# A change to a kernel

A Trainium2 kernel in Tile. Each change is traced through the code before it is run; then its result is given, and at the end why.

## The inputs

From the reference program:

~~~python
kernel_name = 'mk_gnn_ffn_d1_gnn_r8_8d9202'
~~~

The reference program's inputs, by name, type and shape:

~~~text
x: float32 [6250, 256]
src: int32 [206250]
dst: int32 [206250]
L0_gnn_W: float32 [256, 256]
L0_gnn_b: float32 [256]
L0_gnn_prelu_a: float32 [256]
L0_ffn_Wr: float32 [256, 8]
L0_ffn_br: float32 [8]
L0_ffn_W1: float32 [8, 256, 512]
L0_ffn_b1: float32 [8, 512]
L0_ffn_W2: float32 [8, 512, 256]
L0_ffn_b2: float32 [8, 256]
L0_ffn_gamma: float32 [256]
L0_ffn_beta: float32 [256]
~~~

## The kernel

This version passes the check below. Parts that the changes do not touch are left out, as marked.

~~~python
import itertools
import math
from contextlib import ExitStack
import concourse.bass as bass
import concourse.tile as tile
from concourse import mybir
from concourse.bass import ds
from concourse.masks import make_identity
from concourse._compat import with_exitstack
F32 = mybir.dt.float32
BF16 = mybir.dt.bfloat16
F32R = mybir.dt.float32r
F16 = mybir.dt.float16
I32 = mybir.dt.int32
I16 = mybir.dt.int16
AF = mybir.ActivationFunctionType
OP = mybir.AluOpType
AX = mybir.AxisListType
# ... lines 19 to 21 left out
P = 128
FAR = 16383
LN_EPS = 1e-5
# ... lines 25 to 29 left out
def gnn_moe_kernel(
    ctx: ExitStack,
    tc: tile.TileContext,
    x: bass.AP,
    src: bass.AP,
    dst: bass.AP,
    gnn_w: bass.AP,
    gnn_b: bass.AP,
    prelu_a: bass.AP,
    wr: bass.AP,
    br: bass.AP,
    w1: bass.AP,
    b1: bass.AP,
    w2: bass.AP,
    b2: bass.AP,
    gamma: bass.AP,
    beta: bass.AP,
    out: bass.AP,
):
    nc = tc.nc
    N, D = x.shape
    (E,) = src.shape
    NE, _, FF = w1.shape
    NT = -(-N // P)
    ND = D // P
    NF = FF // P
    NCH = -(-E // P)
    NSB = -(-NCH // P)
    NPAD = NT * P
    NC = -(-NPAD // (2 * P))
    NPR = NC * P
    PK = 2 * NT
# ... lines 62 to 74 stand in the diff
    GE = GC * P
    NQ = 14
    NGT = (NT - 4) * QT // (NQ + QT)
    NDT = NT - NGT
    G0 = NDT - 1 - -(-NGT * NQ // QT)
    GM = -(-GC // NQ)
    assert E >= GE and NQ > QT and G0 >= 2
    const = ctx.enter_context(tc.tile_pool(name="const", bufs=1))
    big = ctx.enter_context(tc.tile_pool(name="big", bufs=1))
    main = ExitStack()
    wide = main.enter_context(tc.tile_pool(name="wide", bufs=1))
    ap = main.enter_context(tc.tile_pool(name="ap", bufs=1))
    slots = main.enter_context(tc.tile_pool(name="slots", bufs=1))
    op2 = main.enter_context(tc.tile_pool(name="oh", bufs=2))
    dram = ctx.enter_context(tc.tile_pool(name="dram", bufs=1, space=bass.MemoryType.DRAM))
    def rows_of(i):
        return min(P, N - i * P)
    def node_rows(i):
        r = rows_of(i)
        return [(0, i * P, r)] + ([(r, 0, P - r)] if r < P else [])
    def bcast_row(pool, v, name, eng):
        t = pool.tile([P, v.shape[0]], F32, name=name)
# ... lines 97 to 109 stand in the diff
    bad_i = big.tile([P, 1], I32, name="bad_i")
    mean2 = big.tile([P, NT], F32, name="mean2")
# ... lines 112 to 118 stand in the diff
    g_first = big.tile([P, NGT], F32, name="g_first")
    g_at = big.tile([P, NGT], I32, name="g_at")
    x1_d = dram.tile([NPAD, D], F32, name="x1_d")
    hp2 = [None] * NB_T
    pk_d = dram.tile([NSB * P * P, 2], F32, name="pk_d")
    ident_r = const.tile([P, P], F32R, name="ident_r")
    ident = ident_r.bitcast(F32)
    ident_b = const.tile([P, P], BF16, name="ident_b")
    iota_f = const.tile([P, P], F32, name="iota_f")
    ones = const.tile([P, P], F32, name="ones")
    acc = const.tile([P, D], F32, name="acc")
    back = const.tile([P, NE], F32, name="back")
    iota2 = wide.tile([P, P, 2], BF16, name="iota2")
    keyT = wide.tile([P, NPR], BF16, name="keyT")
    loT = wide.tile([P, NPR], BF16, name="loT")
    early = ap.tile([P, NT * P], F32, name="early", tag="a1")
    room = [0]
    def in_early(words, dtype):
        room[0] += words
        return early[:, room[0] - words : room[0]].bitcast(dtype)
    hk = []
    def h_room(i):
# ... lines 141 to 149 stand in the diff
    with ExitStack() as ph:
        ep = ph.enter_context(tc.tile_pool(name="ep", bufs=1))
        wp = ph.enter_context(tc.tile_pool(name="wp", bufs=1))
        xt_ = ph.enter_context(tc.tile_pool(name="xt_", bufs=2))
        ps_t = ph.enter_context(tc.tile_pool(name="ps_t", bufs=2, space=bass.MemoryType.PSUM))
        ps_h = ph.enter_context(tc.tile_pool(name="ps_h", bufs=2, space=bass.MemoryType.PSUM))
        ps_k = ph.enter_context(tc.tile_pool(name="ps_k", bufs=1, space=bass.MemoryType.PSUM))
        ps_c = ph.enter_context(tc.tile_pool(name="ps_c", bufs=1, space=bass.MemoryType.PSUM))
        fullb = E // (P * P)
        rest = E - fullb * P * P
        rrows, rcols = rest // P, rest % P
        edges = slots.tile([P, 2, NSB, P], I32, name="edges", tag="s1")
        def load_edges(t, v, pad, eng):
# ... lines 163 to 174 left out
            if rcols:
                eng.dma_start(
                    out=t[rrows : rrows + 1, fullb, :rcols],
                    in_=v[E - rcols : E].rearrange("(o e) -> o e", o=1),
                )
            return t
        xbs, x_two = {}, [None]
        def x_load(i):
            if i % 2 == 0:
                x_two[0] = slots.tile([P, 2, TB, D], F32, name="xb", tag=f"s{2 + i // 2}")
            xb = x_two[0][:, i % 2]
            full = min(TB, N // P - i * TB)
            r0 = i * TB * P
            nc.sync.dma_start(
                out=xb[:, :full, :],
                in_=x[r0 : r0 + full * P, :].rearrange("(t p) d -> p t d", p=P),
            )
            for t in range(full, TB):
# ... lines 193 to 203 stand in the diff
        nc.gpsimd.iota(g_i, pattern=[[1, NW], [NW, P]], base=0, channel_multiplier=0)
        g_h = in_early(NG // 2, F16)
        nc.vector.tensor_copy(g_h, g_i)
        mean_m = ep.tile([P, P], F32, name="mean_m")
        nc.vector.memset(mean_m, 1.0 / D)
        ones_b = ep.tile([P, 1], BF16, name="ones_b")
# ... lines 210 to 217 stand in the diff
        nc.gpsimd.memset(acc, 0.0)
        nc.gpsimd.memset(mean2[:, NT - 1 :], 0.0)
        nc.gpsimd.memset(rstd2[:, NT - 1 :], 0.0)
        gi = ep.tile([P, 2 * NGT + 1], I32, name="gi")
# ... lines 222 to 233 stand in the diff
        g_before = ep.tile([P, NGT], F32, name="g_before")
        nc.vector.tensor_scalar(g_before, gi[:, NGT : 2 * NGT], float(NDT), None, op0=OP.is_lt)
        g_part = ep.tile([P, 1], F32, name="g_part")
        nc.vector.tensor_copy(g_part, gi[:, 2 * NGT :])
# ... lines 238 to 254 stand in the diff
        w_c = w_sb
        for k in range(ND):
            nc.vector.tensor_tensor(w_c[:, k, :], w_sb[:, k, :], pw[:, 0], OP.subtract)
        pcnt = ps_c.tile([P, P], F32, name="pcnt")
        s_f = ep.tile([P, NSB], F32, name="s_f")
        cmps = [in_early(NG // 2, BF16) for _ in range(2)]
        nc.vector.tensor_scalar(
            s_f, dst_r[:, :, 0], 0.5, 1.0 / (2 * WP), op0=OP.add, op1=OP.mult
        )
        for b in range(NSB):
            cmp_ = cmps[b % 2]
            nc.vector.tensor_scalar(cmp_, g_h, s_f[:, b : b + 1], None, op0=OP.is_gt)
            for w in range(NW):
                nc.tensor.matmul(
# ... lines 269 to 277 stand in the diff
        pk = slots.tile([P, NSB, P, 2], F32, name="pk", tag="s0")
        hi_i = pk.bitcast(I32)[:, :, :, 1]
        pk_at = pk_d.rearrange("(b p e) f -> p b (e f)", p=P, e=P)
        for b in (slice(0, NSB // 2), slice(NSB // 2, NSB)):
            nc.vector.tensor_scalar(
                hi_i[:, b, :], src_r[:, b, :], 7, None, op0=OP.arith_shift_right
            )
            nc.vector.scalar_tensor_tensor(
                pk[:, b, :, 0], dst_r[:, b, :], float(NT), hi_i[:, b, :], op0=OP.mult, op1=OP.add
            )
            nc.vector.scalar_tensor_tensor(
                pk[:, b, :, 1], hi_i[:, b, :], float(-P), src_r[:, b, :],
                op0=OP.mult, op1=OP.add,
            )
            nc.sync.dma_start(
# ... lines 293 to 299 stand in the diff
        def h_step(m, between):
            if m < NH:
                nt = min(2, NT - 2 * m)
                pt = ps_t.tile([P, 2, ND, P], F32, name="pt")
                for t in range(nt):
                    i, at = divmod(2 * m + t, TB)
                    for k in range(ND):
                        nc.tensor.transpose(
                            pt[:, t, k, :], xbs[i][:, at, k * P : (k + 1) * P], ident
                        )
                xT = xt_.tile([P, 2, ND, P], F32, name="xT")
                nc.scalar.copy(xT[:, :nt], pt[:, :nt])
                turned[m] = nt, xT
            between()
            if m > 0:
                nt, xT = turned.pop(m - 1)
                p = ps_h.tile([P, 2, D], F32, name="p")
                for t in range(nt):
                    for k in range(ND):
                        nc.tensor.matmul(
# ... lines 320 to 326 stand in the diff
                h_step(m, between)
                n -= 1
            return n == 0
        st = ep.tile([P, NT, 6], F32, name="st")
# ... lines 331 to 337 stand in the diff
        wins, runs = {}, {}
        for w in range(NW):
            wins[w] = in_early(WE, I32)
            nc.gpsimd.indirect_dma_start(
# ... lines 342 to 371 stand in the diff
            if u * HG >= NDT * P // 2:
                return
            s = slice(u * HG, (u + 1) * HG)
            pair = []
            at, room_ = 0, unit().bitcast(BF16)
            for v, m in ((loT, P), (keyT, PK)):
                oh = room_[:, at : at + HG * m].rearrange("p (q m t) -> p q m t", m=m, t=2)
                at += HG * m
                nc.vector.tensor_tensor(
                    oh,
                    iota2[:, :m, :].unsqueeze(1).to_broadcast([P, HG // 2, m, 2]),
                    v[:, s].rearrange("p (q t) -> p q t", t=2).unsqueeze(2)
                    .to_broadcast([P, HG // 2, m, 2]),
                    OP.is_equal,
# ... lines 386 to 392 stand in the diff
            s = slice(w * WP, (w + 1) * WP)
            nc.vector.tensor_tensor(
                key, runs[w][:, :, :, 0], q_n[:, s].unsqueeze(2).to_broadcast([P, WP, P]),
                OP.subtract,
            )
        def turn_keys(w):
            key = kts.pop(w)
            s = slice(w * WP, (w + 1) * WP)
            lo = runs[w].rearrange("p j e f -> p j (e f)").bitcast(BF16)
            lo = lo.rearrange("p j (e f) -> p j e f", f=4)
            pks = [ps_k.tile([P, WP, P], BF16, name=f"pk{i}") for i in range(2)]
            for j in range(WP):
                nc.tensor.transpose(pks[0][:, j, :], key[:, j, :], ident_b)
            for j in range(WP):
                nc.tensor.transpose(pks[1][:, j, :], lo[:, j, :, 3], ident_b)
            for v, pk_ in ((keyT, pks[0]), (loT, pks[1])):
                nc.scalar.copy(
# ... lines 410 to 428 stand in the diff
        search(2)
# ... lines 430 to 502 stand in the diff
        br_bc = bcast_row(const, br, "br_bc", nc.sync)
        wr_sb = const.tile([P, ND, NE], F32, name="wr_sb")
        nc.sync.dma_start(out=wr_sb, in_=wr.rearrange("(k p) e -> p k e", p=P))
        np_ = main.enter_context(tc.tile_pool(name="np", bufs=3))
        sp_ = main.enter_context(tc.tile_pool(name="sp", bufs=2))
        gp = main.enter_context(tc.tile_pool(name="gp", bufs=6))
        og = main.enter_context(tc.tile_pool(name="og", bufs=2))
        ps_g = main.enter_context(tc.tile_pool(name="ps_g", bufs=1, space=bass.MemoryType.PSUM))
        ps_a = main.enter_context(tc.tile_pool(name="ps_a", bufs=4, space=bass.MemoryType.PSUM))
        ps_o = main.enter_context(tc.tile_pool(name="ps_o", bufs=3, space=bass.MemoryType.PSUM))
        BG = 4
        NBG = P // 2 // BG
        NHG = P // 2 // HG
        NBH = HG // BG
        tiles, pouts, xs, x1s = {}, {}, {}, {}
        def counts(n, b):
            if n >= NDT:
# ... lines 520 to 522 left out
            pa = ps_a.tile([P, BG, 2, NT], F32, name="pa")
            for i in range(BG):
                w = n * (P // 2) + b * BG + i
                oh_lo, oh_key = ohs[w // HG]
                q, t = divmod(w % HG, 2)
# ... lines 528 to 531 left out
            nc.scalar.copy(
# ... lines 533 to 535 left out
        def own(n):
            a = tiles[n][:, n, :]
            nc.vector.tensor_tensor(a, a.bitcast(F32), ident, OP.add)
        def sums(n, h0, h1):
            if h0 == 0:
                pouts[n] = ps_o.tile([P, 2, D], F32, name="po")
            for h in range(h0, h1):
                g = (n + 1 + h) % NT
                nc.tensor.matmul(
                    pouts[n].rearrange("p k d -> p (k d)"), tiles[n][:, g, :],
                    hp2[g // TB][:, g % TB].rearrange("p k d -> p (k d)"),
                    start=(h == 0), stop=(h == NT - 1),
                )
        def load(n, name="xs"):
            xs[n] = np_.tile([P, D], F32, name=name, bufs=3 if name == "xs" else 1)
            for p0, r0, r in node_rows(n):
                nc.sync.dma_start(out=xs[n][p0 : p0 + r, :], in_=x[r0 : r0 + r, :])
        def node(n):
# ... lines 554 to 557 left out
            nc.vector.scalar_tensor_tensor(
                x1, x1, dinv[:, n : n + 1], b_bc, op0=OP.mult, op1=OP.add
            )
            low = sp_.tile([P, D], F32, name="low")
            nc.vector.scalar_tensor_tensor(low, x1, 0.0, a_bc, op0=OP.min, op1=OP.mult)
            nc.vector.scalar_tensor_tensor(x1, x1, 0.0, low, op0=OP.max, op1=OP.add)
            nc.vector.tensor_tensor(x1, x1, xs.pop(n), OP.add)
            nc.sync.dma_start(out=x1_d[n * P : (n + 1) * P, :], in_=x1)
        def stat(n):
            x1 = x1s.pop(n)
            st = np_.tile([P, 6], F32, name="st2")
            mv = np_.tile([P, 2], F32, name="mv2")
            nc.vector.bn_stats(st, x1)
            nc.vector.bn_aggr(mv, st)
            r = rows_of(n)
            nc.vector.tensor_copy(mean2[:r, n : n + 1], mv[:r, 0:1])
            rs = rstd2[:, n : n + 1]
            nc.vector.tensor_scalar(rs[:r], mv[:r, 1:2], LN_EPS, None, op0=OP.add)
            nc.scalar.activation(rs[:r], rs[:r], AF.Sqrt)
            nc.vector.reciprocal(rs[:r], rs[:r])
            nc.vector.scalar_tensor_tensor(
                acc[:r], x1[:r], rs[:r], acc[:r], op0=OP.mult, op1=OP.add
            )
        def g_edges(g):
            if g >= NGT:
                return
            for v, t in ((src, g_src), (dst, g_dst)):
                nc.gpsimd.indirect_dma_start(
                    out=t[:, g, :], out_offset=None, in_=v.rearrange("(e o) -> e o", o=1),
                    in_offset=bass.IndirectOffsetOnAxis(ap=g_at[:, g : g + 1], axis=0),
                )
        def g_less(g):
            if g >= NGT:
                return
            nc.vector.scalar_tensor_tensor(
# ... lines 593 to 624 stand in the diff
                if j < NGT * GC:
                    g_rows[j] = gp.tile([P, 2 * D], F32R, name="rows")
                    nc.gpsimd.indirect_dma_start(
                        out=g_rows[j], out_offset=None, in_=hl_d,
                        in_offset=bass.IndirectOffsetOnAxis(
                            ap=g_src[:, j // GC, j % GC : j % GC + 1], axis=0
                        ),
                    )
        def g_chunks(q):
            g, r = divmod(q, NQ)
            return g, range(r * GC // NQ, (r + 1) * GC // NQ) if 0 <= g < NGT else ()
        def g_hot(q):
# ... lines 637 to 640 left out
            for i, c in enumerate(chunks):
                nc.scalar.activation(oh[:, i, :], iota_f, AF.Abs, bias=g_neg[:, g, c : c + 1])
            oh = oh[:, : len(chunks), :]
            nc.scalar.activation(oh, oh.bitcast(F32), AF.Relu, scale=-1.0, bias=1.0)
        def g_sums(q):
# ... lines 646 to 648 left out
            n = NDT + g
            if chunks[0] == 0:
                pouts[n] = ps_g.tile([P, 2, D], F32, name="pg")
                nc.tensor.matmul(
                    pouts[n].rearrange("p k d -> p (k d)"), ident_r,
                    hp2[n // TB][:, n % TB].rearrange("p k d -> p (k d)"),
# ... lines 655 to 657 left out
            for i, c in enumerate(chunks):
                nc.tensor.matmul(
                    pouts[n].rearrange("p k d -> p (k d)"), oh[:, i, :],
                    g_rows.pop(g * GC + c), start=False, stop=(c == GC - 1),
                )
# ... lines 663 to 704 stand in the diff
                q = (n - G0) * NHG + c
                g_hot(q)
                one_hots((n + 1) * NHG + c + 1)
                for b in range(NBH):
                    counts(n + 1, c * NBH + b)
                sums(n, c * NT // NHG, (c + 1) * NT // NHG)
                done, since = divmod(q, NQ)
                done += NDT - 1
                if since == 0 and NDT <= done < NT:
                    node(done)
                if c == 1 and n > 0:
                    node(n - 1)
                    if n + 2 < NDT:
# ... lines 718 to 720 left out
                if since == 2 and NDT <= done < NT:
                    stat(done)
                if since == NQ - QT and NDT - 1 <= done < NT - 1:
                    load(done + 1, "xg")
                if c == 3 and n > 0:
                    stat(n - 1)
                g_sums(q)
                if since == 1 and q > 0:
# ... lines 729 to 739 stand in the diff
            stat(done)
        stat(NDT - 1)
        order.close()
    TN = 4
# ... lines 744 to 746 left out
    late = ctx.enter_context(tc.tile_pool(name="late", bufs=1))
    hp = ctx.enter_context(tc.tile_pool(name="hp", bufs=2))
    xp = ctx.enter_context(tc.tile_pool(name="xp", bufs=AH + 3))
# ... lines 750 to 758 left out
    def take(i):
        yt = xp.tile([P, TN, D], F32, name="yt")
        xt = xp.tile([P, TN, D], F32, name="xt")
        xT = hp.tile([P, ND, TN * P], F32, name="xT2", bufs=AH + 1)
        ahead[i] = yt, xT, xt
        fill(i)
    def fill(i):
        t0, nt = groups[i]
        nc.sync.dma_start(
            out=ahead[i][2][:, :nt, :],
            in_=x1_d[t0 * P : (t0 + nt) * P, :].rearrange("(t p) d -> p t d", p=P),
        )
    def turn(i, ps_x, eng):
        t0, nt = groups[i]
# ... lines 773 to 784 left out
    def biases(i):
        _, nt = groups[i]
# ... lines 787 to 793 left out
    with ExitStack() as ph:
# ... lines 795 to 801 left out
        def route(rp, ps_r, beside, turns):
            junk = rp.tile([P, NT], F32, name="junk")
# ... lines 804 to 845 left out
            first = [col("i0"), col("i1")]
# ... lines 847 to 884 left out
        def otherwise():
            bad = nc.values_load(bad_i[0:1, 0:1], min_val=0, max_val=1)
            with tc.For_i(0, bad), ExitStack() as ph:
                fp = ph.enter_context(tc.tile_pool(name="fp", bufs=1))
                ps_f = ph.enter_context(tc.tile_pool(name="ps_f", bufs=1, space=bass.MemoryType.PSUM))
                NCF = E // P
                left = E - NCF * P
                NTF = N // P
# ... lines 893 to 912 left out
                def degrees(c):
                    d_i = of_chunk(dst, c, FAR, "d_i")
                    h_i = fp.tile([P, 1], I32, name="h_i")
                    nc.vector.tensor_scalar(h_i, d_i, 7, None, op0=OP.arith_shift_right)
                    l_i = fp.tile([P, 1], I32, name="l_i")
                    nc.vector.tensor_scalar(l_i, d_i, P - 1, None, op0=OP.bitwise_and)
                    hl_f = fp.tile([P, 2], F32, name="hl_f")
                    nc.vector.tensor_copy(hl_f[:, 0:1], h_i)
                    nc.vector.tensor_copy(hl_f[:, 1:2], l_i)
                    oh_h = fp.tile([P, NT], F32, name="oh_h")
                    nc.vector.tensor_scalar(oh_h, iota_f[:, :NT], hl_f[:, 0:1], None, op0=OP.is_equal)
                    oh_l = fp.tile([P, P], F32, name="oh_l")
                    nc.vector.tensor_scalar(oh_l, iota_f, hl_f[:, 1:2], None, op0=OP.is_equal)
                    pd = ps_f.tile([P, D], F32, name="pg")[:, :NT]
                    nc.tensor.matmul(pd, oh_l, oh_h, start=True, stop=True)
                    nc.vector.tensor_tensor(deg_f, deg_f, pd, OP.add)
# ... lines 929 to 937 left out
                def layernorm_of(v, mean, rstd):
                    st = fp.tile([P, 6], F32, name="st_o")
# ... lines 940 to 954 left out
                def scaled_h(t):
# ... lines 956 to 960 left out
                    pt = ps_f.tile([P, ND, P], F32, name="pt_o")
# ... lines 962 to 972 left out
                    at = total[:, NTF, :] if t is None else (
# ... lines 974 to 980 left out
                def messages(c):
# ... lines 982 to 984 left out
                    nc.gpsimd.indirect_dma_start(
                        out=g_f, out_offset=None, in_=hs_d,
                        in_offset=bass.IndirectOffsetOnAxis(ap=s_i2, axis=0),
# ... lines 988 to 990 left out
                    with tc.For_i(0, NT) as t:
# ... lines 992 to 996 left out
                        at = total[:, ds(t, 1), :].rearrange("p o d -> p (o d)")
                        nc.vector.tensor_tensor(at, at, pg, OP.add)
                def first_out(t):
                    at = total[:, NTF, :] if t is None else (
# ... lines 1001 to 1007 left out
                    lo = fp.tile([P, D], F32, name="lo_o")
# ... lines 1009 to 1040 left out
        with ExitStack() as once:
            rp = once.enter_context(tc.tile_pool(name="rp", bufs=1))
            ps_r = once.enter_context(
                tc.tile_pool(name="ps_r", bufs=1, space=bass.MemoryType.PSUM)
# ... lines 1045 to 1071 left out
    with ExitStack() as ph:
        op_ = ph.enter_context(tc.tile_pool(name="op", bufs=3))
# ... lines 1074 to 1077 left out
        def layer_1(i):
            t0, nt = groups[i]
# ... lines 1080 to 1093 left out
        def layer_2(i):
            t0, nt = groups[i]
            yt, _, xt = ahead.pop(i)
            hT = hTs.pop(i)
            st = op_.tile([P, TN, 6], F32, name="st3")
            mv = op_.tile([P, TN, 2], F32, name="mv3")
            rs = op_.tile([P, TN], F32, name="rs3")
# ... lines 1101 to 1162 left out
~~~

## The check

Each version is built for the chip and then run in the instruction-level simulator with its race detector on. The run must end, and the outputs must be finite and agree with the reference within bounds. A version can fail by a data race, a semaphore race, a deadlock, NaN or inf, wrong values, a read of memory that it has not written, or a refusal by the build. The simulator fills memory that was never written with NaN and refuses most reads of bytes that still belong to an earlier tile. Tile gives a tile its slot at its first write; tiles of one tag take their slots in the order in which the code first writes them, while other ready work may be reordered; a deadlock over slots is found when the kernel is built.

## Change 1, to the kernel above

~~~diff
--- before.py
+++ after.py
@@ -62,13 +62,15 @@
     TB = 7
     WP = 5
     WE = 512
-    mu = 2.0 * E / N
+    mu = 1.0 * E / N
+    WD = 2 * WP
     spans = [
-        (max(0, int(j * mu - 6 * math.sqrt(j * mu))),
-         min(WE, P + int(j * mu + 6 * math.sqrt(j * mu)))) for j in range(WP)
+        (max(0, int(k * mu - 6 * math.sqrt(k * mu))),
+         min(WE, P + int(k * mu + 6 * math.sqrt(k * mu)))) for k in range(WD)
     ]
-    whole = [(0, WE)] * WP
+    whole = [(0, WE)] * WD
     assert NT % TB == 0 and D == 2 * P and N % 2 == 0 and PK <= P and E >= WE and NC % WP == 0
+    assert N % (2 * NC) == 0
     NB_T = NT // TB
     QT = 4
     GC = 36
@@ -97,13 +99,17 @@
         eng.dma_start(out=t, in_=v.partition_broadcast(P))
         return t
     NW = NC // WP
-    WA = 3
+    WA = 5
     HG = 16
     def unit():
         return op2.tile([P, HG * (P + PK) // 2], F32, name="unit")
-    assert HG * (P + PK) // 2 >= WP * P * 2
+    assert HG * (P + PK) // 2 >= WP * P * 2 <= TB * D and NB_T % 2 == 1
     HK = NT // 2
-    assert NT == 2 * HK + 1
+    RAW = 30
+    SQ = 4
+    SL = -(-(E - 1) // (SQ * P))
+    SLOT = [1, 2, 3, 5, 6, 0, 4]
+    assert NT == 2 * HK + 1 and HK < RAW <= NT and SL < 2 * D
     dinv = big.tile([P, NT], F32, name="dinv")
     rs = big.tile([P, NT], F32, name="rs")
     sc = big.tile([P, NT], F32, name="sc")
@@ -112,7 +118,14 @@
     rstd2 = big.tile([P, NT], F32, name="rstd2")
     hs_d = dram.tile([NPAD, D], F32, name="hs_d")
     hl_d = dram.tile([NPAD, 2 * D], F32, name="hl_d")
-    tot = big.tile([P, 4], F32, name="tot")
+    tot = big.tile([P, SQ + 2], F32, name="tot")
+    lb = big.tile([P, 2 * NC + 1], F32, name="lb")
+    lo_s = big.tile([P, NW, WD], F32, name="lo_s")
+    hi_s = big.tile([P, NW, WD], F32, name="hi_s")
+    st_f = big.tile([P, NW], F32, name="st_f")
+    real = big.tile([P, 1], F32, name="real")
+    so_i = big.tile([P, SQ], I32, name="so_i")
+    deg_d = dram.tile([P, 2 * NC], F32, name="deg_d")
     g_src = big.tile([P, NGT, GC], I32, name="g_src")
     g_dst = big.tile([P, NGT, GC], I32, name="g_dst")
     g_neg = g_dst.bitcast(F32)
@@ -141,9 +154,8 @@
         t = ap.tile([P, NT * P], F32, name="hk", tag=f"a{i}")
         hk.append((i * HK, HK, t[:, : HK * D].rearrange("p (t d) -> p t d", d=D)))
     h_room(0)
-    hk2 = wide.tile([P, 1, D], F32, name="hk2")
     def h_at(n, m=1):
-        i = min(n // HK, 2)
+        i = n // HK
         return hk[i][2][:, n - i * HK : n - i * HK + m, :]
     order = ExitStack()
     order.enter_context(tc.manual_schedule(engines={PE, DVE, ACT, SP, POOL}))
@@ -193,11 +205,13 @@
                 for p0, r0, r in node_rows(i * TB + t):
                     nc.sync.dma_start(out=xb[p0 : p0 + r, t, :], in_=x[r0 : r0 + r, :])
             xbs[i] = xb
+            if i == NB_T - 1:
+                xbs[NB_T] = x_two[0][:, 1].rearrange("p t d -> p (t d)")
         w_sb = ep.tile([P, ND, D], F32, name="w_sb")
         nc.scalar.dma_start(out=w_sb, in_=gnn_w.rearrange("(k p) n -> p k n", p=P))
         dst_r = load_edges(edges[:, 0], dst, FAR, nc.sync)
         src_r = load_edges(edges[:, 1], src, 0, nc.scalar)
-        for i in range(2):
+        for i in range(3):
             x_load(i)
         NG = NW * P
         g_i = in_early(NG, I32)
@@ -210,8 +224,8 @@
         nc.vector.memset(ones_b, 1.0)
         ident_0 = ep.tile([P, P], F32, name="ident_0")
         make_identity(nc, ident_0)
-        q_i = ep.tile([P, NC], I32, name="q_i")
-        nc.gpsimd.iota(q_i, pattern=[[2, NC]], base=0, channel_multiplier=2 * NC)
+        q_i = ep.tile([P, 2 * NC + 1], I32, name="q_i")
+        nc.gpsimd.iota(q_i, pattern=[[1, 2 * NC + 1]], base=0, channel_multiplier=2 * NC)
         iota_i = in_early(2 * P, I32).rearrange("p (i t) -> p i t", t=2)
         nc.gpsimd.iota(iota_i, pattern=[[1, P], [0, 2]], base=0, channel_multiplier=0)
         nc.gpsimd.memset(ones, 1.0)
@@ -222,12 +236,16 @@
         nc.gpsimd.iota(gi[:, :NGT], pattern=[[P, NGT]], base=NDT * P, channel_multiplier=0)
         nc.gpsimd.iota(gi[:, NGT : 2 * NGT], pattern=[[-1, NGT]], base=0, channel_multiplier=1)
         nc.gpsimd.iota(gi[:, 2 * NGT :], pattern=[[0, 1]], base=0, channel_multiplier=GC)
-        q_f = ep.tile([P, NC], F32, name="q_f")
+        q_f = ep.tile([P, 2 * NC + 1], F32, name="q_f")
         nc.vector.tensor_copy(q_f, q_i)
-        q_a = ep.tile([P, NC], F32, name="q_a")
+        q_a = ep.tile([P, 2 * NC + 1], F32, name="q_a")
         nc.vector.tensor_scalar(q_a, q_f, -1.0, 0.5, op0=OP.mult, op1=OP.add)
         q_n = ep.tile([P, NC], F32, name="q_n")
-        nc.vector.tensor_scalar(q_n, q_f, float(NT), None, op0=OP.mult)
+        nc.vector.tensor_scalar(
+            q_n, q_f[:, : 2 * NC].rearrange("p (c t) -> p c t", t=2)[:, :, 0], float(NT), None,
+            op0=OP.mult,
+        )
+        nc.vector.tensor_scalar(real, q_f[:, 0:1], float(N), None, op0=OP.is_lt)
         nc.vector.tensor_copy(ident_r, ident_0)
         nc.vector.tensor_copy(ident_b, ident_0)
         nc.vector.tensor_copy(g_first, gi[:, :NGT])
@@ -238,17 +256,13 @@
         nc.vector.tensor_copy(iota_f, iota_i[:, :, 0])
         nc.vector.tensor_copy(iota2, iota_i)
         nc.vector.tensor_scalar(back, iota_f[:, :NE], float(NE), None, op0=OP.subtract)
-        base = ep.tile([P, NW, WP], F32, name="base")
-        for j in range(WP):
-            for wa, wz, (e0, e1) in ((0, NW - 1, spans[j]), (NW - 1, NW, whole[j])):
-                nc.gpsimd.memset(
-                    base[:, wa:wz, j], e0 + (e1 - e0) / 2.0 if j < WA else float(e0)
-                )
-        none = ep.tile([P, NC], F32, name="none")
-        nc.vector.tensor_scalar(none, q_f, float(N), float(WE), op0=OP.is_ge, op1=OP.mult)
-        nc.vector.tensor_tensor(
-            base, base, none.rearrange("p (w j) -> p w j", j=WP), OP.add
-        )
+        base = ep.tile([P, NW, WD], F32, name="base")
+        for k, (e0, e1) in enumerate(spans):
+            nc.gpsimd.memset(
+                base[:, : NW - 1, k], e0 + (e1 - e0) / 2.0 if k < WA else float(e0)
+            )
+        nc.gpsimd.memset(base[:, NW - 1, :WA], WE / 2.0)
+        nc.gpsimd.memset(base[:, NW - 1, WA:], 0.0)
         pw = ps_h.tile([P, 2, D], F32, name="p")
         for k in range(ND):
             nc.tensor.matmul(pw[:, 0], mean_m, w_sb[:, k, :], start=(k == 0), stop=(k == ND - 1))
@@ -269,9 +283,8 @@
                     pcnt[:, w : w + 1], cmp_[:, w * P : (w + 1) * P], ones_b,
                     start=(b == 0 and w == 0), stop=(b == NSB - 1), skip_group_check=True,
                 )
-        st_f = ep.tile([P, NW], F32, name="st_f")
         st_i = ep.tile([P, NW], I32, name="st_i")
-        st_a = ep.tile([P, NW, WP], F32, name="st_a")
+        st_a = ep.tile([P, NW, WD], F32, name="st_a")
         nc.vector.tensor_scalar(st_f, pcnt[:, :NW], 1.0, 0.0, op0=OP.subtract, op1=OP.max)
         nc.vector.tensor_scalar(st_f, st_f, float(P), float(E - WE), op0=OP.mult, op1=OP.min)
         nc.vector.tensor_copy(st_i, st_f)
@@ -293,7 +306,7 @@
                 out=pk_at[:, b, :], in_=pk[:, b].rearrange("p b e f -> p b (e f)")
             )
         nc.vector.tensor_tensor(
-            st_a, st_f.unsqueeze(2).to_broadcast([P, NW, WP]), base, OP.add
+            st_a, st_f.unsqueeze(2).to_broadcast([P, NW, WD]), base, OP.add
         )
         turned = {}
         NH = -(-NT // 2)
@@ -320,7 +333,12 @@
                             p[:, t], xT[:, t, k, :], w_c[:, k, :],
                             start=(k == 0), stop=(k == ND - 1),
                         )
-                nc.scalar.copy(h_at(2 * (m - 1), nt), p[:, :nt])
+                n = 2 * (m - 1)
+                if n < RAW:
+                    nc.scalar.copy(h_at(n, nt), p[:, :nt])
+                else:
+                    for t in range(nt):
+                        parts(n + t, p[:, t])
         steps = iter(range(NH + 1))
         def h_some(n, between=lambda: None):
             for m in itertools.islice(steps, n):
@@ -331,7 +349,7 @@
         def x_stats(i):
             for t in range(TB):
                 nc.vector.bn_stats(st[:, i * TB + t, :], xbs[i][:, t, :])
-        r_f = ep.tile([P, NC], F32, name="r_f")
+        r_f = ep.tile([P, 2 * NC + 1], F32, name="r_f")
         r_i = ep.tile([P, NC], I32, name="r_i")
         junk = in_early(WE // 2, BF16)
         junk_a = in_early(WE // 2, BF16)
@@ -342,30 +360,47 @@
                 out=wins[w], out_offset=None, in_=dst.rearrange("(e o) -> e o", o=1),
                 in_offset=bass.IndirectOffsetOnAxis(ap=st_i[:, w : w + 1], axis=0),
             )
+        for k, (e0, e1) in enumerate(spans):
+            nc.gpsimd.memset(lo_s[:, : NW - 1, k], float(e0) if e0 > 0 else -1.0)
+            nc.gpsimd.memset(hi_s[:, : NW - 1, k], float(e1))
+        nc.gpsimd.memset(lo_s[:, NW - 1, :], -1.0)
+        nc.gpsimd.memset(hi_s[:, NW - 1, :], float(WE))
+        nc.gpsimd.memset(tot, 0.0)
+        nc.gpsimd.iota(so_i, pattern=[[SL, SQ]], base=0, channel_multiplier=SQ * SL)
+        def below(w, c, e0, e1):
+            nc.vector.tensor_scalar(
+                junk[:, e0:e1], wins[w][:, e0:e1], q_f[:, c : c + 1], 0.0,
+                op0=OP.is_lt, op1=OP.add, accum_out=r_f[:, c : c + 1],
+            )
         def search(w):
-            c0 = w * WP
-            for j, (e0, e1) in enumerate(spans if w < NW - 1 else whole):
-                c = c0 + j
-                if j < WA:
+            c0 = w * WD
+            for k, (e0, e1) in enumerate(spans if w < NW - 1 else whole):
+                c = c0 + k
+                if k < WA:
                     nc.scalar.activation(
                         junk_a[:, e0:e1], wins[w][:, e0:e1], AF.Sign, bias=q_a[:, c : c + 1],
                         accum_out=r_f[:, c : c + 1],
                     )
                 else:
-                    nc.vector.tensor_scalar(
-                        junk[:, e0:e1], wins[w][:, e0:e1], q_f[:, c : c + 1], 0.0,
-                        op0=OP.is_lt, op1=OP.add, accum_out=r_f[:, c : c + 1],
-                    )
-            for j0, j1, by in ((WA, WP, 1.0), (0, WA, -0.5)):
+                    below(w, c, e0, e1)
+            if w == NW - 1:
+                below(w, c0 + WD, 0, WE)
+            for k0, k1, by in ((WA, WD, 1.0), (0, WA, -0.5)):
                 nc.vector.scalar_tensor_tensor(
-                    r_i[:, c0 + j0 : c0 + j1], r_f[:, c0 + j0 : c0 + j1], by, st_a[:, w, j0:j1],
+                    lb[:, c0 + k0 : c0 + k1], r_f[:, c0 + k0 : c0 + k1], by, st_a[:, w, k0:k1],
                     op0=OP.mult, op1=OP.add,
                 )
-            runs[w] = unit()[:, : WP * P * 2].rearrange("p (j e f) -> p j e f", j=WP, f=2)
-            for j in itertools.chain(range(WA, WP), range(WA)):
+            nc.vector.tensor_copy(
+                r_i[:, w * WP : (w + 1) * WP],
+                lb[:, c0 : c0 + WD].rearrange("p (j t) -> p j t", t=2)[:, :, 0],
+            )
+            at = xbs[NB_T - 1 + 1] if w == 2 else unit()
+            runs[w] = at[:, : WP * P * 2].rearrange("p (j e f) -> p j e f", j=WP, f=2)
+            for j in range(WP):
+                c = w * WP + j
                 nc.gpsimd.indirect_dma_start(
                     out=runs[w][:, j].rearrange("p e f -> p (e f)"), out_offset=None, in_=pk_d,
-                    in_offset=bass.IndirectOffsetOnAxis(ap=r_i[:, c0 + j : c0 + j + 1], axis=0),
+                    in_offset=bass.IndirectOffsetOnAxis(ap=r_i[:, c : c + 1], axis=0),
                 )
         ohs = {}
         def one_hots(u):
@@ -386,7 +421,6 @@
                 )
                 pair.append(oh)
             ohs[u] = pair
-        ev = slots.tile([P, NPR, 2], BF16, name="ev", tag=f"s{NB_T - 1}")
         kts = {}
         def keys(w):
             key = kts[w] = wp.tile([P, WP, P], BF16, name="key")
@@ -410,19 +444,62 @@
                     v.rearrange("s (p c) -> s p c", c=NC)[:, :, s],
                     pk_.rearrange("s c p -> s p c"),
                 )
-        def key_hots(w):
-            s = slice(w * WP, (w + 1) * WP)
-            k = keyT.rearrange("s (p c) -> s p c", c=NC)[:, :, s]
-            e = ev.rearrange("s (p c) j -> s p c j", c=NC)[:, :, s, :]
-            nc.vector.tensor_scalar(e[:, :, :, 0], k, float(NT), None, op0=OP.is_lt)
+        for i in range(3, NB_T):
+            x_load(i)
+        dm = ep.tile([P, NT], F32, name="dm")
+        va = ep.tile([P, NT], F32, name="va")
+        def x_rstd():
+            nc.vector.tensor_tensor(dm, st[:, :, 1], st[:, :, 4], OP.subtract)
+            nc.vector.tensor_tensor(va, st[:, :, 2], st[:, :, 5], OP.add)
+            nc.vector.scalar_tensor_tensor(dm, dm, 0.25, dm, op0=OP.mult, op1=OP.mult)
+            nc.vector.scalar_tensor_tensor(va, va, 1.0 / D, dm, op0=OP.mult, op1=OP.add)
+            nc.vector.tensor_scalar(va, va, LN_EPS, None, op0=OP.add)
+            nc.scalar.activation(rs, va, AF.Sqrt)
+            nc.vector.reciprocal(rs, rs)
+        deg = ep.tile([P, 2 * NC], F32, name="deg")
+        deg_r = ep.tile([NT, P], F32, name="deg_r")
+        def degrees():
+            nc.vector.tensor_tensor(deg, lb[:, 1:], lb[:, : 2 * NC], OP.subtract)
+            nc.vector.tensor_scalar(deg, deg, 0.0, real, op0=OP.max, op1=OP.mult)
+            nc.sync.dma_start(out=deg_d, in_=deg)
+            nc.sync.dma_start(
+                out=deg_r,
+                in_=deg_d.rearrange("p k -> (p k)")[:NPAD].rearrange("(t i) -> t i", i=P),
+            )
+        def scales():
+            pdeg = pcnt[:, NW : NW + NT]
+            nc.tensor.transpose(pdeg, deg_r, ident[:NT, :NT])
+            nc.scalar.activation(dinv, pdeg, AF.Sqrt, bias=1.0)
+            nc.vector.reciprocal(dinv, dinv)
+            nc.vector.tensor_tensor(sc, rs, dinv, OP.mult)
+        left = [min(TB, NT - i * TB) for i in range(NB_T)]
+        def parts(n, h):
+            i, t = divmod(n, TB)
+            if hp2[i] is None:
+                hp2[i] = slots.tile([P, TB, 2, D], F32R, name=f"hp{i}", tag=f"s{SLOT[i]}")
+            s = sc[:, n : n + 1]
+            hi, lo = (hp2[i][:, t, k, :] for k in range(2))
+            nc.scalar.activation(hi, h, AF.Copy, scale=s)
             nc.vector.scalar_tensor_tensor(
-                e[:, :, :, 1], k, float(2 * NT), e[:, :, :, 0], op0=OP.is_lt, op1=OP.subtract
-            )
-        for i in range(2, NB_T):
-            x_load(i)
+                lo, h, s, hi.bitcast(F32), op0=OP.mult, op1=OP.subtract
+            )
+            left[i] -= 1
+            if left[i] == 0:
+                nc.sync.dma_start(
+                    out=hl_d[i * TB * P : (i + 1) * TB * P, :]
+                    .rearrange("(t p) d -> p t d", p=P),
+                    in_=hp2[i].rearrange("p t k d -> p t (k d)").bitcast(F32),
+                )
+        kept = iter(range(RAW))
+        def kept_parts(k):
+            for n in itertools.islice(kept, k):
+                parts(n, h_at(n)[:, 0, :])
+        def turned_keys(w):
+            keys(w)
+            turn_keys(w)
         h_some(2)
         search(0)
-        h_some(2)
+        h_some(1)
         search(1)
         x_stats(0)
         h_some(2)
@@ -430,73 +507,56 @@
         x_stats(1)
         h_some(2)
         search(3)
+        x_stats(2)
+        h_some(2)
+        search(4)
+        degrees()
+        h_room(1)
+        x_stats(3)
+        turned_keys(0)
+        h_some(2)
+        x_stats(4)
+        turned_keys(1)
+        h_some(2)
+        x_stats(5)
         h_some(1)
-        search(4)
-        x_stats(2)
-        h_room(1)
-        hk.append((2 * HK, 1, hk2))
-        h_some(2)
-        dm = ep.tile([P, NT], F32, name="dm")
-        va = ep.tile([P, NT], F32, name="va")
-        for w in range(NW):
-            keys(w)
-            turn_keys(w)
-            if w + 3 < NB_T:
-                x_stats(w + 3)
-            if w + 4 == NB_T:
-                nc.vector.tensor_tensor(dm, st[:, :, 1], st[:, :, 4], OP.subtract)
-                nc.vector.tensor_tensor(va, st[:, :, 2], st[:, :, 5], OP.add)
-                nc.vector.scalar_tensor_tensor(dm, dm, 0.25, dm, op0=OP.mult, op1=OP.mult)
-                nc.vector.scalar_tensor_tensor(va, va, 1.0 / D, dm, op0=OP.mult, op1=OP.add)
-                nc.vector.tensor_scalar(va, va, LN_EPS, None, op0=OP.add)
-                nc.scalar.activation(rs, va, AF.Sqrt)
-            if w + 1 == NW:
-                nc.vector.reciprocal(rs, rs)
-            h_some(2 if w + 1 < NW else 1)
-            key_hots(w)
-        pdeg = pcnt[:, NW : NW + NT]
-        for n in range(NT):
-            nc.tensor.matmul(
-                pdeg[:, n : n + 1],
-                ev[:, n * P // 2 : (n + 1) * P // 2, :].rearrange("s i j -> s (i j)"), ones_b,
-                start=True, stop=True, skip_group_check=True,
-            )
-        deg = ep.tile([P, NT], F32, name="deg")
-        nc.vector.tensor_scalar(deg, pdeg, 1.0, None, op0=OP.add)
-        nc.scalar.activation(dinv, deg, AF.Sqrt)
-        nc.vector.reciprocal(dinv, dinv)
-        nc.vector.tensor_tensor(sc, rs, dinv, OP.mult)
-        def parts(n):
-            i, t = divmod(n, TB)
-            if t == 0:
-                hp2[i] = slots.tile([P, TB, 2, D], F32R, name=f"hp{i}", tag=f"s{i}")
-            h = h_at(n)[:, 0, :]
-            s = sc[:, n : n + 1]
-            hi, lo = (hp2[i][:, t, k, :] for k in range(2))
-            nc.scalar.activation(hi, h, AF.Copy, scale=s)
-            nc.vector.scalar_tensor_tensor(
-                lo, h, s, hi.bitcast(F32), op0=OP.mult, op1=OP.subtract
-            )
-        ns = iter(range(NT))
-        def some_parts(k):
-            for n in itertools.islice(ns, k):
-                parts(n)
-        made = 0
-        while h_some(1, lambda: some_parts(3)):
+        turned_keys(2)
+        x_stats(6)
+        h_some(1)
+        x_rstd()
+        h_some(1)
+        scales()
+        h_some(1)
+        made = RAW // 2
+        while h_some(1, lambda: kept_parts(2)):
             made += 1
-            if made in (3, 5):
-                one_hots(made // 4)
+            if made == RAW // 2 + 2:
+                turned_keys(3)
+            if made == RAW // 2 + 4:
+                turned_keys(4)
+            if made in (RAW // 2 + 5, RAW // 2 + 7):
+                one_hots((made - RAW // 2 - 5) // 2)
+        kept_parts(21 - 2 * (NH + 1 - RAW // 2 - 1))
+        in_tile = ep.tile([NT, 1], F32, name="in_tile")
+        nc.vector.tensor_reduce(in_tile, deg_r, AX.X, OP.add)
+        many = ep.tile([NT, 2], F32, name="many")
+        nc.vector.tensor_scalar(
+            many[:, 0:1], g_before[:NT, 0:1], -1.0, 1.0, op0=OP.mult, op1=OP.add
+        )
+        nc.vector.scalar_tensor_tensor(
+            tot[:NT, SQ + 1 : SQ + 2], in_tile, float(GE), many[:, 0:1],
+            op0=OP.is_gt, op1=OP.mult,
+        )
+        g_sum = ep.tile([NT, NGT], F32, name="g_sum")
+        nc.vector.tensor_scalar(g_sum, g_before[:NT], in_tile, None, op0=OP.mult)
         pto = ps_h.tile([P, 2, D], F32, name="p")
-        nc.tensor.matmul(pto[:NT, 0, :P], deg, ones, start=True, stop=True)
-        tto = ep.tile([P, P], F32, name="tto")
-        nc.scalar.copy(tto[:NT], pto[:NT, 0, :P])
-        nc.tensor.matmul(pto[:, 1, :NGT], tto[:NT], g_before[:NT], start=True, stop=True)
+        nc.tensor.matmul(pto[:, 0, :NGT], ones[:NT], g_sum, start=True, stop=True)
         g_s = ep.tile([P, NGT], F32, name="g_s")
-        nc.vector.tensor_tensor(g_s, pto[:, 1, :NGT], g_first, OP.subtract)
-        nc.vector.tensor_scalar(g_s, g_s, 0.0, float(E - GE), op0=OP.max, op1=OP.min)
+        nc.vector.tensor_scalar(
+            g_s, pto[:, 0, :NGT], 0.0, float(E - GE), op0=OP.max, op1=OP.min
+        )
         nc.vector.tensor_scalar(g_at, g_s, g_part, None, op0=OP.add)
-        nc.vector.tensor_reduce(tot[:, 3:4], deg[:, NDT:], AX.X, OP.add)
-        nc.vector.tensor_reduce(tot[:, 0:1], deg, AX.X, OP.add)
+        nc.vector.tensor_scalar(so_i, so_i, float(E - 1 - SL), None, op0=OP.min)
     with main:
         b_bc = bcast_row(wide, gnn_b, "b_bc", nc.sync)
         a_bc = bcast_row(wide, prelu_a, "a_bc", nc.sync)
@@ -593,32 +653,60 @@
                 g_neg[:, g, :], g_dst[:, g, :], -1.0,
                 g_first[:, g : g + 1].to_broadcast([P, GC]), op0=OP.mult, op1=OP.add,
             )
+        sorts = []
+        def g_sorts():
+            for q in range(SQ):
+                t = gp.tile([P, 2 * D], I32, name="piece", tag="rows")
+                nc.gpsimd.indirect_dma_start(
+                    out=t[:, : SL + 1], out_offset=None, in_=dst.rearrange("(e o) -> e o", o=1),
+                    in_offset=bass.IndirectOffsetOnAxis(ap=so_i[:, q : q + 1], axis=0),
+                )
+                sorts.append(t)
+        def g_sorted(q):
+            t = sorts[q]
+            some = sp_.tile([P, D], F32, name="low").bitcast(BF16)[:, :SL]
+            nc.vector.scalar_tensor_tensor(
+                some, t[:, :SL], 0.0, t[:, 1 : SL + 1], op0=OP.add, op1=OP.is_gt,
+                accum_out=tot[:, q : q + 1],
+            )
         def g_check():
-            least = np_.tile([P, 1], F32, name="least", bufs=1)
-            nc.vector.tensor_reduce(least, keyT, AX.X, OP.min)
-            nc.vector.tensor_scalar(tot[:, 1:2], least, 0.0, None, op0=OP.is_lt)
-            some = sp_.tile([P, D], F32, name="low").bitcast(BF16)[:, : NGT * GC]
-            flat = g_neg.rearrange("p g c -> p (g c)")
-            nc.vector.tensor_scalar(some, flat, 0.5, None, op0=OP.is_lt)
-            nc.vector.scalar_tensor_tensor(
-                some, flat, 0.5 - P, some, op0=OP.is_gt, op1=OP.mult
-            )
-            nc.vector.tensor_reduce(tot[:, 2:3], some, AX.X, OP.add)
-            nc.vector.tensor_tensor(tot[:, 2:3], tot[:, 3:4], tot[:, 2:3], OP.subtract)
-            pt = ps_o.tile([P, 2, D], F32, name="po")[:, 0, :3]
-            nc.tensor.matmul(pt, ones, tot[:, :3], start=True, stop=True)
-            bad_f = np_.tile([P, 3], F32, name="bad_f", bufs=1)
+            K = 2 * NC
+            some = sp_.tile([P, D], F32, name="low")
+            rel, bad = some[:, : K + 1], some[:, K + 1 : 2 * K + 2 + NC]
+            first = np_.tile([P, D], F32, name="xs")[:, : K + 1]
+            nc.vector.tensor_scalar(first, lb, float(E), None, op0=OP.is_lt)
+            nc.vector.tensor_tensor(
+                rel[:, :K].rearrange("p (w k) -> p w k", k=WD),
+                lb[:, :K].rearrange("p (w k) -> p w k", k=WD),
+                st_f.unsqueeze(2).to_broadcast([P, NW, WD]), OP.subtract,
+            )
+            nc.vector.tensor_tensor(rel[:, K:], lb[:, K:], st_f[:, NW - 1 :], OP.subtract)
+            nc.vector.tensor_tensor(
+                bad[:, :K], rel[:, :K], hi_s.rearrange("p w k -> p (w k)"), OP.is_ge
+            )
+            nc.vector.tensor_scalar(bad[:, K : K + 1], rel[:, K:], float(WE), None, op0=OP.is_ge)
+            nc.vector.tensor_tensor(bad[:, : K + 1], bad[:, : K + 1], first, OP.mult)
+            nc.vector.tensor_tensor(
+                rel[:, :K], rel[:, :K], lo_s.rearrange("p w k -> p (w k)"), OP.is_le
+            )
+            nc.vector.tensor_tensor(bad[:, :K], bad[:, :K], rel[:, :K], OP.add)
+            a, z = (
+                lb[:, t : t + K].rearrange("p (c t) -> p c t", t=2)[:, :, k]
+                for t, k in ((0, 0), (1, 1))
+            )
+            nc.vector.tensor_tensor(bad[:, K + 1 :], z, a, OP.subtract)
             nc.vector.tensor_scalar(
-                bad_f[:, 0:1], pt[:, 0:1], float(E + NPAD), None, op0=OP.not_equal
-            )
-            nc.vector.scalar_tensor_tensor(
-                bad_f[:, 0:1], pt[:, 1:2], 0.5, bad_f[:, 0:1], op0=OP.is_gt, op1=OP.max
-            )
-            nc.vector.scalar_tensor_tensor(
-                bad_f[:, 0:1], pt[:, 2:3], float(NGT * P), bad_f[:, 0:1],
-                op0=OP.not_equal, op1=OP.max,
-            )
-            nc.vector.tensor_copy(bad_i, bad_f[:, 0:1])
+                bad[:, K + 1 :], bad[:, K + 1 :], float(P), None, op0=OP.is_gt
+            )
+            nc.vector.tensor_reduce(tot[:, SQ : SQ + 1], bad, AX.X, OP.add)
+            nc.vector.tensor_tensor(
+                tot[:, SQ : SQ + 1], tot[:, SQ : SQ + 1], real, OP.mult
+            )
+            pt = ps_o.tile([P, 2, D], F32, name="po")[:, 0, : SQ + 2]
+            nc.tensor.matmul(pt, ones, tot, start=True, stop=True)
+            bad_f = np_.tile([P, 1], F32, name="bad_f", bufs=1)
+            nc.vector.tensor_reduce(bad_f, pt, AX.X, OP.add)
+            nc.vector.tensor_scalar(bad_i, bad_f, 0.5, None, op0=OP.is_gt)
         g_rows, g_hots, g_put = {}, {}, itertools.count()
         def fetch(n):
             for j in itertools.islice(g_put, n):
@@ -663,42 +751,34 @@
             fetch(len(chunks))
         for n in range(3):
             load(n)
-        def keep(i):
-            nc.sync.dma_start(
-                out=hl_d[i * TB * P : (i + 1) * TB * P, :].rearrange("(t p) d -> p t d", p=P),
-                in_=hp2[i].rearrange("p t k d -> p t (k d)").bitcast(F32),
-            )
+        g_sorts()
+        for g in range(3):
+            g_edges(g)
         def counts_of(n, c):
             for b in range(NBH):
                 counts(n, c * NBH + b)
-        kept, summed = 0, 0
-        for n in ns:
-            parts(n)
-            if n % TB == TB - 1 or n == HK + 2:
-                for kept in range(kept, (n + 1) // TB):
-                    keep(kept)
-                kept = (n + 1) // TB
-            if n == HK + 2:
-                counts_of(0, 0)
-                counts_of(0, 1)
-                one_hots(2)
-            if n == HK + 5:
-                counts_of(0, 2)
-                one_hots(3)
-            if n == HK + 7:
-                counts_of(0, 3)
-            if n > HK + 7:
-                sums(0, summed, n)
-                summed = n
+        kept_parts(HK - 21)
+        counts_of(0, 0)
+        one_hots(2)
+        counts_of(0, 1)
+        one_hots(3)
+        kept_parts(2)
+        counts_of(0, 2)
+        kept_parts(2)
+        counts_of(0, 3)
+        kept_parts(RAW)
         own(0)
         one_hots(NHG)
         one_hots(NHG + 1)
-        sums(0, summed, NT)
-        for c in range(NHG):
+        sums(0, 0, NT // 2)
+        counts_of(1, 0)
+        one_hots(NHG + 2)
+        counts_of(1, 1)
+        one_hots(NHG + 3)
+        sums(0, NT // 2, NT)
+        for c in range(2, NHG):
             counts_of(1, c)
             one_hots(NHG + 2 + c) if c < 3 else None
-        for g in range(3):
-            g_edges(g)
         assert NHG == QT
         for n in range(1, NDT):
             for c in range(NHG):
@@ -729,11 +809,13 @@
                     g_edges(q // NQ + 3)
                 if since == 9 and q > 0:
                     g_less(q // NQ + 3)
+                if n == 1:
+                    g_sorted(c)
             if n == max(G0 - 2, 1):
                 for g in range(3):
                     g_less(g)
                 fetch(6)
-            if n == NDT - 3:
+            if n == max(G0 - 2, 1) + 2:
                 g_check()
         node(NDT - 1)
         if since < 2:
~~~

### Trace

1. The diff in order.
- Constants: `WD = 10` search columns per window, `WA = 5`, `RAW = 30`, `SQ = 4`, `SL`, `SLOT`, new asserts.
- `big` gains `lb`, `lo_s`, `hi_s`, `st_f`, `real`, `so_i`; DRAM gains `deg_d`.
- `hk2` goes; `h_at` uses `n // HK`.
- `xbs[NB_T]` is the spare half of tag `s5`; three x blocks load first.
- `q_i`, `q_f`, `q_a`, `r_f` widen to 2·NC+1; `base` is rebuilt.
- `h_step` sends n ≥ RAW straight to `parts`.
- `search` fills `lb`; `runs[2]` moves out of `unit()`.
- `ev`, `key_hots` and the `pdeg` matmuls go; `degrees`, `scales`, `kept_parts` come in.
- The h/search/key sequence is reordered; `g_at` is computed differently.
- `g_sorts`, `g_sorted` and a new `g_check` use tags `rows`, `low`, `xs`.
- The `keep` loop before the main loop becomes `kept_parts` calls mixed with `counts_of`.

2. Sizes. `SLOT` has 7 entries and TB = 7, so NB_T = 7 and NT = 49. This fits `PK <= P` (98) and the odd-NT assert. NC = 25, NW = 5, HK = 24, NH = 25, `steps = range(26)`. NPR = 3200. HG·(P+PK)/2 = 1808 ≥ 1280 ≤ 1792, so the unit assert holds.

3. Degree path. `lb` has 51 columns. Each `search(w)` writes c0..c0+4 from the Sign sums, c0+5..c0+9 from DVE, and w = 4 adds column 50 through `below`. The second write group is k in 5..9 then 0..4. Does column 50 get its start offset? `for k0, k1, by in ((WA, WD, 1.0), ...)` covers only up to c0+9 = 49; column 50 of `lb` comes from no printed added line. The hunk shows `below(w, c0 + WD, 0, WE)` writing `r_f[:, 50]`, while `degrees` reads `lb[:, 1:]`, which includes column 50.

4. Recheck of step 3. `lb[:, c0 + k0 : c0 + k1]` at w = 4 gives 45:50 and 40:45. Column 50 is read by `nc.vector.tensor_tensor(deg, lb[:, 1:], ...)` with no printed writer. Unprinted lines of `h_step` and others do not name `lb`, which is new, and every new line is in the diff. So `lb[:, 50]` is read unwritten, in `degrees` and again in `g_check`. This would be a runtime failure, met only if the kernel builds.

5. Units, two slots. First writes go runs0, runs1, runs3, runs4, oh0, oh1. The gather for runs3 waits for `turned_keys(0)`, traced after `search(4)`. That call needs DVE, PE and ACT work that follows `search(4)`, and `search(4)` reads `wins[4]`, gathered earlier. No loop forms: only Pool waits. oh0 follows `turned_keys(3)` and oh1 follows `turned_keys(4)`. Closed.

6. Slots for hp tiles. n = 30 writes hp4 in s6, which is free. n = 0 writes hp0 in s1, after the edges are used. n = 35 writes hp5 in s0, after pk is sent. n = 42 comes at m = 22 and takes s4, whose tiles 28..41 are transposed by m = 20. n = 21 takes s5 after `turned_keys(2)` and m = 24. Closed.

7. How many h steps run before the `while`? The calls are 2, 1, 2, 2 (after `x_stats(1)`), 2 (after `x_stats(2)`), 2, 2, 1, 1, 1, 1. The sum is 17, so m = 0..16 are consumed. m = 15 writes h 28 and 29, the last raw ones. m = 16, after `scales()`, writes parts 30 and 31. Remaining m = 17..25 give nine true returns of `h_some(1, ...)`. The tenth call finds `steps` exhausted, runs no `between`, and returns False. Each true trip calls `kept_parts(2)`: m = 17 makes 0 and 1, m = 21 makes 8 and 9, m = 25 makes 16 and 17. That is 18 parts.

8. Then `kept_parts(21 - 2 * (NH + 1 - RAW // 2 - 1))` = 21 − 2·10 = 1, making part 18. The total is 19, while the expression takes ten trips and aims at 21. In `main`, `kept_parts(HK - 21)` makes 3 more: 19, 20, 21. So 22 parts are issued when `counts_of(0, 0)` is reached. h 22 and 23 are still unread in hk[0], tag `a0` (h 0..23).

9. Does `counts_of(0, 0)` need that slot? The allocation in `counts` is in omitted lines. `tiles[n]` is indexed `[:, g, :]` with 49 blocks of 128, exactly the `NT * P` words (25,088 bytes) given to the `ap` tiles. The old order started tile 0 at n = HK+2, after all of hk[0] was read but with hk[1] still live, which fits `a0` for tile 0. A home elsewhere would cost 25 KB. Slots take 100,352 bytes, ap 50,176, oh 14,464, keyT and loT 12,800, rows 12,288; with xs, low, big, const and og little remains of about 208 KiB. The new figures `HK - 21` and 21 also aim at exactly 24 parts before this call.

10. Follow the wait. ACT's `nc.scalar.copy` in `counts(0, 0)` is the first write of tile 0 and needs hk[0] released. That release needs `parts(22)` and `parts(23)`, whose `nc.scalar.activation(hi, h, AF.Copy, scale=s)` is traced by the later `kept_parts(2)`, after `counts_of(0, 1)`. The order is under `tc.manual_schedule` with ACT included, and the Trainium skill's ScalarE and PSUM pages describe ACT as strict FIFO. The copy waits for instructions behind it: a cycle on slots, found at build.

11. `g_check`. G0 = 3 with NGT = 10 and NDT = 39, so it runs after n = 3. `first` takes an `xs` buffer of three. Loads 0..2 are followed by one after each `node`, apparently `load(n + 2)` (omitted line). After n = 3, xs 3, 4 and 5 would be live, and `node(3)` frees one only later on DVE. This would be a second cycle of the same kind, resting on an unseen line.

12. Weighing. The unwritten `lb[:, 50]` appears only in the simulator. The `a0` cycle appears earlier, when the kernel is built, on the fixed order. `g_check` points the same way. The forecast is a deadlock at build, with the unwritten read as the next fault behind it.

Verdict before the run: it deadlocks (chance of passing: 4 in 100).

### Result

The version deadlocked.

~~~text
DeadlockException: Deadlock detected!
Tile a_t_1144 (needed by I-1150, InstTensorCopy from kernel.py::592) is waiting for a slot of tag 'a0' of pool 'ap' (bufs=1); all of that tag's slots are held by hk_107.
Tile pa_1172 (needed by I-1173, InstMatmult from kernel.py::588) is waiting for a slot of tag 'pa' (without tag= or offset=, a tile's tag is its name) of pool 'ps_a' (bufs=4); all of that tag's slots are held by pa_1145, pa_1151, pa_1157, pa_1163.
Tile unit_1196 (needed by I-1197, InstTensorTensor from kernel.py::415) is waiting for a slot of tag 'unit' (without tag= or offset=, a tile's tag is its name) of pool 'oh' (bufs=2); all of that tag's slots are held by unit_1013, unit_1169.
If the tiles on a line above must be live at the same time, raise bufs= for their tag or give some of them another tag.
  line 1241, in kernel: with _tile.TileContext(nc) as tc:
~~~

## Trying a fix

Steps 8 to 10 found this fault: `a_t_1144` needs tag `a0`, held by `hk_107`, because 18 + 1 + 3 parts precede `counts_of(0, 0)`; the `pa` and `unit` lines follow from that stall. Nine trips subtract 18, not 20. Steps 4 and 11 found the `lb[:, 50]` and likely `xs` faults, also mended.

~~~diff
--- before.py
+++ after.py
@@ -386,4 +386,7 @@
             if w == NW - 1:
                 below(w, c0 + WD, 0, WE)
+                nc.vector.tensor_tensor(
+                    lb[:, c0 + WD :], r_f[:, c0 + WD :], st_f[:, w:], OP.add
+                )
             for k0, k1, by in ((WA, WD, 1.0), (0, WA, -0.5)):
                 nc.vector.scalar_tensor_tensor(
@@ -537,5 +540,5 @@
             if made in (RAW // 2 + 5, RAW // 2 + 7):
                 one_hots((made - RAW // 2 - 5) // 2)
-        kept_parts(21 - 2 * (NH + 1 - RAW // 2 - 1))
+        kept_parts(21 - 2 * (NH - RAW // 2 - 1))
         in_tile = ep.tile([NT, 1], F32, name="in_tile")
         nc.vector.tensor_reduce(in_tile, deg_r, AX.X, OP.add)
@@ -674,5 +677,5 @@
             some = sp_.tile([P, D], F32, name="low")
             rel, bad = some[:, : K + 1], some[:, K + 1 : 2 * K + 2 + NC]
-            first = np_.tile([P, D], F32, name="xs")[:, : K + 1]
+            first = some[:, 2 * K + 2 + NC : 3 * K + 3 + NC]
             nc.vector.tensor_scalar(first, lb, float(E), None, op0=OP.is_lt)
             nc.vector.tensor_tensor(
~~~

The pre-main total becomes 18 + 3 = 21, and `HK - 21` adds 3, so all 24 readers of `hk_107` precede tile 0. Column 50 gets its count plus the last window's start. `first` takes columns 127 to 177 of the 256 in `some`, disjoint from `rel` and `bad`, so no space or `xs` slot is needed. The risk is a later slot cycle or wrong value in the many reordered parts, hidden so far by the build failure. Chance of passing: 77 in 100.

The patched version passed the check.

The pass confirms that the patch cures the slot cycle: 21 + 3 = 24 parts now precede tile 0. No order is added and no part of the change is given up; `kept_parts(HK - 19)` in `main` would likely serve as well. The `lb` and `xs` hunks were not tested alone, the `xs` one rests on a left-out load line, and the patched version was not run on a chip.

## Why change 1 failed

The rule that decides the case: a one-slot tag passes to its next tile only after the last reader of the old one, so on a fixed engine order no reader of the old tile may stand behind the next tile's first write on the same engine, or wait for that write through another engine. It comes from `tc.manual_schedule` and the message. The old kernel kept it by calling `counts_of(0, 0)` only at `n == HK + 2`, after h 0..26.

A second fault lay behind it, by the code: a value must be written before it is read, and nothing wrote column 50 of `lb`.

On a chip. The build stops while the instructions are being ordered, so no program exists and nothing reaches a chip.

The trace in hindsight. The forecast was right. Steps 7 and 8 decided it, and step 10 followed the wait; the counts hold on recounting. Step 9 placed tile 0 in `a0` by sizes because the allocation line is left out; the message confirms it.

Step 10 is false in one citation: "The Trainium skill's ScalarE and PSUM pages describe ACT as strict FIFO". The pages that state it are the TensorE and PSUM pages, so the citation of the ScalarE page is wrong; the order itself holds.

Steps 3 and 4, the unwritten `lb` column, hold by the code, but no run showed that fault, since the build stopped first. Step 11, a fourth `xs` tile in `g_check`, rested on an unseen `load(n + 2)` line, and no message named it.

To carry over. When a manually scheduled kernel splits the reads of a one-slot tile over counted iterator calls, sum the items each call consumes. Check that no reader of the old tile is queued behind the first write of the next tile of that tag on the same engine, or depends on that write through another engine.
